# A change to a kernel

A Trainium2 kernel in Tile for eight cores. Each change is traced through the code before it is run; then its result is given, and at the end why.

## The reference

~~~python
import numpy as np
import jax
import jax.numpy as jnp
def _softmax(x, axis=-1):
    return jax.nn.softmax(x, axis=axis)
def _gelu(x):
    return jax.nn.gelu(x, approximate=True)
def _silu(x):
    return jax.nn.silu(x)
def _sigmoid(x):
    return jax.nn.sigmoid(x)
def _layernorm(x, axis=-1, eps=1e-05):
    m = jnp.mean(x, axis=axis, keepdims=True)
    v = jnp.var(x, axis=axis, keepdims=True)
    return (x - m) / jnp.sqrt(v + eps)
def _scatter_add(tgt, idx, src, axis=0):
    return tgt.at[idx].add(src)
def _segment_sum(src, seg, n):
    return jax.ops.segment_sum(src, seg, n)
kernel_name = 'mk_adj_resnorm_d2_adj_r2_282e44'
def setup_float32(seed: int=0):
    np.random.seed(seed)
    _w = jnp.asarray
    def _rec_inputs():
        import jax
        import jax.numpy as jnp
        _gk = jax.random.key(0)
        x = -0.0002928 + 1 * jax.random.normal(jax.random.fold_in(_gk, 1), (8, 1024, 128), jnp.float32)
        _a = jax.random.bernoulli(jax.random.fold_in(_gk, 2), 0.00390625, (1024, 1024))
        _a = jnp.logical_or(_a, jnp.swapaxes(_a, -1, -2))
        _a = jnp.logical_or(_a, jnp.eye(1024, dtype=bool))
        _af = _a.astype(jnp.float32)
        _af = _af * jax.random.uniform(jax.random.fold_in(_gk, 3), (1024, 1024), jnp.float32, 0.05, 1)
        adj = _af
        return (x, adj)
    x, adj = _rec_inputs()
    def _L0_gnn_setup():
        import jax, jax.numpy as jnp
        import numpy as np
        N = 2048
        NFEAT, NHID, NCLASS = (128, 256, 128)
        B = 4
        def _slconv(x, adj, S, W):
            support = jnp.einsum('bnf,fh->bnh', x, W)
            weighting = adj * S
            return jnp.einsum('nm,bmh->bnh', weighting, support)
        key = jax.random.key(0)
        ks = jax.random.split(key, 6)
        x = jax.random.normal(ks[0], (B, N, NFEAT), dtype=jnp.float32)
        adj = jax.random.uniform(ks[1], (N, N), dtype=jnp.float32)
        S = jnp.ones((N, N), dtype=jnp.float32)
        W1 = jax.random.normal(ks[2], (NFEAT, NHID), dtype=jnp.float32) / np.sqrt(NFEAT)
        W2 = jax.random.normal(ks[3], (NHID, 2 * NHID), dtype=jnp.float32) / np.sqrt(NHID)
        W3 = jax.random.normal(ks[4], (2 * NHID, NCLASS), dtype=jnp.float32) / np.sqrt(2 * NHID)
        return {'x': x, 'adj': adj, 'S': S, 'W1': W1, 'W2': W2, 'W3': W3}
    _L0_gnn_all = _L0_gnn_setup()
    _L0_gnn_in = {k: v for k, v in _L0_gnn_all.items() if k in ('W1', 'W2', 'W3')}
    del _L0_gnn_all
    def _L1_gnn_setup():
        import jax, jax.numpy as jnp
        import numpy as np
        B, T, D, H = (64, 1024, 128, 128)
        MAX_SKIP = 4
        def _lstm_last(Wih, Whh, bih, bhh, xs):
            N, _, Hd = xs.shape
            bias = bih + bhh
            def step(carry, x_t):
                h, c = carry
                g = x_t @ Wih.T + h @ Whh.T + bias
                i, f, gg, o = jnp.split(g, 4, axis=-1)
                c = jax.nn.sigmoid(f) * c + jax.nn.sigmoid(i) * jnp.tanh(gg)
                h = jax.nn.sigmoid(o) * jnp.tanh(c)
                return ((h, c), None)
            init = (jnp.zeros((N, Hd), xs.dtype), jnp.zeros((N, Hd), xs.dtype))
            (h_last, _), _ = jax.lax.scan(step, init, jnp.swapaxes(xs, 0, 1))
            return h_last
        key = jax.random.key(0)
        ks = jax.random.split(key, 8)
        s = 0.05
        x = jax.random.normal(ks[0], (B, T, D), jnp.float32)
        adj = jax.random.uniform(ks[1], (T, T), jnp.float32) / T
        Wg0 = jax.random.normal(ks[2], (D, H), jnp.float32) * s
        bg0 = jnp.zeros((H,), jnp.float32)
        Wg1 = jax.random.normal(ks[3], (H, H), jnp.float32) * s
        bg1 = jnp.zeros((H,), jnp.float32)
        Wih = jax.random.normal(ks[4], (MAX_SKIP, 4 * H, H), jnp.float32) * s
        Whh = jax.random.normal(ks[5], (MAX_SKIP, 4 * H, H), jnp.float32) * s
        bih = jax.random.normal(ks[6], (MAX_SKIP, 4 * H), jnp.float32) * s
        bhh = jax.random.normal(ks[7], (MAX_SKIP, 4 * H), jnp.float32) * s
        return dict(x=x, adj=adj, Wg0=Wg0, bg0=bg0, Wg1=Wg1, bg1=bg1, Wih=Wih, Whh=Whh, bih=bih, bhh=bhh)
    _L1_gnn_all = _L1_gnn_setup()
    _L1_gnn_in = {k: v for k, v in _L1_gnn_all.items() if k in ('Wg0', 'bg0', 'Wg1', 'bg1', 'Wih', 'Whh', 'bih', 'bhh')}
    del _L1_gnn_all
    return {'x': x, 'adj': adj, 'L0_gnn_W1': _L0_gnn_in['W1'], 'L0_gnn_W2': _L0_gnn_in['W2'], 'L0_gnn_W3': _L0_gnn_in['W3'], 'L1_gnn_Wg0': _L1_gnn_in['Wg0'], 'L1_gnn_bg0': _L1_gnn_in['bg0'], 'L1_gnn_Wg1': _L1_gnn_in['Wg1'], 'L1_gnn_bg1': _L1_gnn_in['bg1'], 'L1_gnn_Wih': _L1_gnn_in['Wih'], 'L1_gnn_Whh': _L1_gnn_in['Whh'], 'L1_gnn_bih': _L1_gnn_in['bih'], 'L1_gnn_bhh': _L1_gnn_in['bhh']}
def reference_float32(x, adj, L0_gnn_W1, L0_gnn_W2, L0_gnn_W3, L1_gnn_Wg0, L1_gnn_bg0, L1_gnn_Wg1, L1_gnn_bg1, L1_gnn_Wih, L1_gnn_Whh, L1_gnn_bih, L1_gnn_bhh):
    import jax
    import jax.numpy as jnp
    def _L0_gnn_ref(x, adj, S, W1, W2, W3):
        import jax, jax.numpy as jnp
        import numpy as np
        N = 2048
        NFEAT, NHID, NCLASS = (128, 256, 128)
        B = 4
        def _slconv(x, adj, S, W):
            support = jnp.einsum('bnf,fh->bnh', x, W)
            weighting = adj * S
            return jnp.einsum('nm,bmh->bnh', weighting, support)
        h = jax.nn.relu(_slconv(x, adj, S, W1))
        h = jax.nn.relu(_slconv(h, adj, S, W2))
        return _slconv(h, adj, S, W3)
    def _L1_gnn_ref(x, adj, Wg0, bg0, Wg1, bg1, Wih, Whh, bih, bhh):
        import jax, jax.numpy as jnp
        import numpy as np
        B, T, D, H = (64, 1024, 128, 128)
        MAX_SKIP = 4
        def _lstm_last(Wih, Whh, bih, bhh, xs):
            N, _, Hd = xs.shape
            bias = bih + bhh
            def step(carry, x_t):
                h, c = carry
                g = x_t @ Wih.T + h @ Whh.T + bias
                i, f, gg, o = jnp.split(g, 4, axis=-1)
                c = jax.nn.sigmoid(f) * c + jax.nn.sigmoid(i) * jnp.tanh(gg)
                h = jax.nn.sigmoid(o) * jnp.tanh(c)
                return ((h, c), None)
            init = (jnp.zeros((N, Hd), xs.dtype), jnp.zeros((N, Hd), xs.dtype))
            (h_last, _), _ = jax.lax.scan(step, init, jnp.swapaxes(xs, 0, 1))
            return h_last
        h = jax.nn.relu(jnp.einsum('ts,bsh->bth', adj, x @ Wg0 + bg0))
        h = jax.nn.relu(jnp.einsum('ts,bsh->bth', adj, h @ Wg1 + bg1))
        Bv, Tv, Hd = h.shape
        for p in range(1, MAX_SKIP + 1):
            nw = Tv // p
            wins = h[:, :nw * p, :].reshape(Bv * nw, p, Hd)
            last = _lstm_last(Wih[p - 1], Whh[p - 1], bih[p - 1], bhh[p - 1], wins)
            idx = jnp.arange(nw) * p + (p - 1)
            h = h.at[:, idx, :].set(last.reshape(Bv, nw, Hd))
        return h
    x = _layernorm(x + _L0_gnn_ref(x, adj, adj, L0_gnn_W1, L0_gnn_W2, L0_gnn_W3), axis=-1)
    x = _layernorm(x + _L1_gnn_ref(x, adj, L1_gnn_Wg0, L1_gnn_bg0, L1_gnn_Wg1, L1_gnn_bg1, L1_gnn_Wih, L1_gnn_Whh, L1_gnn_bih, L1_gnn_bhh), axis=-1)
    return x
_drawn_inputs = setup_float32
def setup_float32(seed=0):
    import zlib
    import numpy as np
    out = dict(_drawn_inputs(seed))
    spreads = {'L1_gnn_bg0': (0.0, 0.1), 'L1_gnn_bg1': (0.0, 0.487)}
    factors = {'L1_gnn_Whh': 8.0, 'L1_gnn_bih': 3.003, 'L1_gnn_bhh': 3.059}
    for name, (base, spread) in spreads.items():
        noise = np.random.default_rng([zlib.crc32(name.encode()), seed]).standard_normal(out[name].shape)
        drawn = base * np.exp(spread * noise) if base else spread * noise
        out[name] = jnp.asarray(drawn.astype(out[name].dtype))
    for name, factor in factors.items():
        out[name] = (out[name] * factor).astype(out[name].dtype)
    return out
def setup_inputs():
    return {k: jnp.asarray(v).astype(jnp.bfloat16) for k, v in setup_float32(0).items()}
def reference(**inputs):
    out = reference_float32(**{k: v.astype(jnp.float32) for k, v in inputs.items()})
    return jax.tree.map(lambda v: v.astype(jnp.bfloat16), out)
~~~

## The kernel

This version passes the check below.

~~~python
from contextlib import ExitStack
import concourse.bass as bass
import concourse.tile as tile
from concourse import mybir
from concourse.replica_groups import get_cc_xor_peer_info
ENG = mybir.EngineType
BF = mybir.dt.bfloat16
F32 = mybir.dt.float32
ACT = mybir.ActivationFunctionType
ALU = mybir.AluOpType
PSUM = bass.MemoryType.PSUM
P = 128
EPS = 1e-5
STREAMS = ((0, 384), (384, 768), (768, 1024))
GATES = (1, 0, 3, 2)
def input_shard_spec():
    return {"x": (("core_a", "core_b", "hbm"), None, None)}
def kernel(tc, ins, outs):
    nc = tc.nc
    out = outs[0]
    x, adj = ins["x"], ins["adj"]
    with (
        tc.tile_pool(name="const", bufs=1) as const,
        tc.tile_pool(name="work", bufs=2) as work,
        tc.tile_pool(name="cell", bufs=4) as cell,
    ):
        ones = const.tile([P, 512], BF, name="ones")
        nc.vector.memset(ones[:], 1.0)
        xs = const.tile([P, 8, P], BF, name="xs")
        nc.scalar.dma_start(out=xs[:], in_=x[0].rearrange("(t p) f -> p t f", p=P))
        w1 = const.tile([P, 256], BF, name="w1")
        nc.scalar.dma_start(out=w1[:], in_=ins["L0_gnn_W1"][:, :])
        at = const.tile([P, 8, 1024], BF, name="at")
        wt = const.tile([P, 8, 1024], BF, name="wt")
        for nt in range(8):
            nc.sync.dma_start_transpose(
                out=at[:, :, nt * P:(nt + 1) * P], in_=adj[nt * P:(nt + 1) * P, :]
            )
        w2 = const.tile([P, 2, 512], BF, name="w2")
        nc.sync.dma_start(out=w2[:], in_=ins["L0_gnn_W2"].rearrange("(k p) h -> p k h", p=P))
        w3 = const.tile([P, 4, P], BF, name="w3")
        nc.sync.dma_start(out=w3[:], in_=ins["L0_gnn_W3"].rearrange("(k p) h -> p k h", p=P))
        wg = []
        for l in range(2):
            t = const.tile([P, P], BF, name=f"wg{l}")
            nc.sync.dma_start(out=t[:], in_=ins[f"L1_gnn_Wg{l}"][:, :])
            wg.append(t)
        bg0 = const.tile([P, P], BF, name="bg0")
        nc.sync.dma_start(out=bg0[:], in_=ins["L1_gnn_bg0"].rearrange("(o h) -> o h", o=1).to_broadcast([P, P]))
        bg1_all = const.tile([P, P], BF, name="bg1_all")
        nc.sync.dma_start(out=bg1_all[:], in_=ins["L1_gnn_bg1"].rearrange("(o h) -> o h", o=1).to_broadcast([P, P]))
        wihT = const.tile([P, 1, 2048], BF, name="wihT")
        whhT = const.tile([P, 1, 1536], BF, name="whhT")
        nc.sync.dma_start_transpose(out=wihT[:], in_=ins["L1_gnn_Wih"].rearrange("s g h -> (s g) h"))
        nc.sync.dma_start_transpose(out=whhT[:], in_=ins["L1_gnn_Whh"][1:4].rearrange("s g h -> (s g) h"))
        bias = const.tile([P, 2048], BF, name="bias")
        nc.gpsimd.memset(bias[:], 0.0)
        nc.sync.dma_start(out=bias[0:1, :], in_=ins["L1_gnn_bih"].rearrange("(o s) g -> o (s g)", o=1))
        nc.sync.dma_start(out=bias[1:2, :], in_=ins["L1_gnn_bhh"].rearrange("(o s) g -> o (s g)", o=1))
        mhalf = const.tile([P, 8], F32, name="mhalf")
        nc.vector.memset(mhalf[:], -0.5)
        frac = const.tile([P, 1], BF, name="frac")
        nc.vector.memset(frac[:], 1.0 / P)
        ident = const.tile([P, P], BF, name="ident")
        nc.gpsimd.memset(ident[:], 1.0)
        nc.gpsimd.affine_select(
            out=ident[:], in_=ident[:], pattern=[[-1, P]], base=0, channel_multiplier=1,
            compare_op=ALU.is_equal, fill=0.0,
        )
        warm = work.tile([P, 1], BF, name="warm")
        nc.scalar.activation(warm[:], ones[:, 0:1], ACT.Sigmoid)
        early = const.tile([P, 2, 2, P], BF, name="early")
        late = const.tile([P, 3, 2, P], BF, name="late")
        mine = [early[:], late[:, 0], late[:, 1], late[:, 2]]
        every = [const.tile([P, 8, 2, 2, P], BF, name="every0")]
        every += [const.tile([P, 8, 2, P], BF, name=f"every{i}") for i in range(1, 4)]
        def centered(t, k, name):
            s = work.tile([P, k], F32, name="s" + name)
            for i in range(0, k, 2):
                nc.vector.tensor_reduce(
                    out=s[:, i:i + 2], in_=t[:, i:i + 2, :], axis=mybir.AxisListType.X, op=ALU.add, negate=True
                )
            nc.vector.tensor_scalar_mul(out=s[:], in0=s[:], scalar1=1.0 / P)
            c = const.tile([P, k, P], BF, name="c" + name)
            nc.gpsimd.tensor_tensor(
                out=c[:], in0=t[:], in1=s[:].rearrange("p (k o) -> p k o", o=1).to_broadcast([P, k, P]), op=ALU.add
            )
            return c
        yb = const.tile([P, 1024], BF, name="yb")
        sq = const.tile([P, 1024], BF, name="sq")
        u0 = const.tile([P, 8, P], BF, name="u0")
        rstd = const.tile([P, 8], F32, name="rstd")
        toss = const.tile([P, 2], F32, name="toss")
        h0T = const.tile([P, 1024], BF, name="h0T")
        u1 = const.tile([P, 8, P], BF, name="u1")
        x1T = const.tile([P, 1024], BF, name="x1T")
        epst = const.tile([P, 1], F32, name="epst")
        nc.vector.memset(epst[:], EPS)
        cmat = const.tile([P, P + 1], BF, name="cmat")
        nc.gpsimd.memset(cmat[:, P:], 1.0 / P)
        nc.gpsimd.tensor_scalar(out=cmat[:, :P], in0=ident[:], scalar1=1.0 / P, scalar2=None, op0=ALU.subtract)
        H = const.tile([P, 1024], BF, name="H")
        last = const.tile([P, 256], BF, name="last")
        psum = ExitStack()
        banks = psum.enter_context(tc.tile_pool(name="banks", bufs=8, space=PSUM))
        if True:
            free = [banks.tile([P, 512], F32, name="bank") for _ in range(8)]
            a2p = [[free.pop(0) for nh in range(2)] for c in range(2)]
            def mm():
                free.append(free.pop(0))
                return free[-1]
            def take():
                return free.pop(0)
            ps = mm()
            for i in range(8):
                nc.tensor.matmul(ps[:], lhsT=ones[:, :P], rhs=ones[:], start=True, stop=True)
            h1 = const.tile([P, 8, 256], BF, name="h1")
            def layer2(i):
                for nh in range(i // 4 + 1):
                    hi = min(i + 1, nh * 4 + 4)
                    for c in range(2):
                        nc.tensor.matmul(
                            a2p[c][nh][:, :hi * P - nh * 512], lhsT=h1[:, i, c * P:(c + 1) * P],
                            rhs=wt[:, i, nh * 512:hi * P], start=i == nh * 4, stop=i == 7, skip_group_check=True,
                        )
                    if nh == i // 4:
                        for mt in range(i):
                            for c in range(2):
                                nc.tensor.matmul(
                                    a2p[c][nh][:, i * P - nh * 512:(i + 1) * P - nh * 512],
                                    lhsT=h1[:, mt, c * P:(c + 1) * P], rhs=wt[:, mt, i * P:(i + 1) * P],
                                    start=False, stop=False, skip_group_check=True,
                                )
            manual = ExitStack()
            manual.enter_context(tc.manual_schedule(engines={ENG.PE, ENG.Activation, ENG.DVE, ENG.Pool, ENG.SP}))
            a1s = [None] * 8
            def layer1(nt):
                ns = slice(nt * P, (nt + 1) * P)
                nc.vector.tensor_tensor(out=wt[:, :, ns], in0=at[:, :, ns], in1=at[:, :, ns], op=ALU.mult)
                ps = mm()
                for mt in range(8):
                    nc.tensor.matmul(ps[:, :P], lhsT=xs[:, mt, :], rhs=wt[:, mt, ns], start=mt == 0, stop=mt == 7)
                a1s[nt] = work.tile([P, P], BF, name="a1")
                nc.scalar.activation(a1s[nt][:], ps[:, :P], ACT.Copy)
            def expand1(nt):
                ps = mm()
                nc.tensor.matmul(ps[:, :256], lhsT=a1s[nt][:], rhs=w1[:], start=True, stop=True)
                nc.scalar.activation(h1[:, nt, :], ps[:, :256], ACT.Relu)
            xT = const.tile([P, 512], BF, name="xT")
            xcT = const.tile([P, 512], BF, name="xcT")
            def turn():
                ps = mm()
                for mt in range(4):
                    nc.tensor.matmul(ps[:, mt * P:(mt + 1) * P], lhsT=xs[:, mt, :], rhs=ident[:], start=True, stop=True)
                nc.scalar.activation(xT[:], ps[:], ACT.Copy)
            def center():
                ps = mm()
                nc.tensor.matmul(ps[:], lhsT=cmat[:, :P], rhs=xT[:], start=True, stop=True)
                nc.scalar.activation(xcT[:], ps[:], ACT.Copy)
            for nt in range(8):
                layer1(nt)
                if nt == 0:
                    turn()
                if nt:
                    expand1(nt - 1)
                if nt == 1:
                    center()
                if nt > 1:
                    layer2(nt - 2)
            expand1(7)
            layer2(6)
            layer2(7)
            xc = centered(xs[:, 4:8, :], 4, "x")
            w3c = centered(w3, 4, "w")
            s3 = const.tile([P, 8, P], BF, name="s3")
            a2 = const.tile([P, 2, 1024], BF, name="a2")
            h2 = const.tile([P, 4, 1024], BF, name="h2")
            def evac_relu(eng, out, ps):
                if eng:
                    nc.vector.tensor_scalar_max(out=out, in0=ps, scalar1=0.0)
                else:
                    nc.scalar.activation(out, ps, ACT.Relu)
            def evac(eng, out, ps):
                if eng:
                    nc.vector.tensor_copy(out=out, in_=ps)
                else:
                    nc.scalar.activation(out, ps, ACT.Copy)
            def hidden(nh, hcs):
                ns = slice(nh * 512, nh * 512 + 512)
                for hc in hcs:
                    ps = mm()
                    for k in range(2):
                        nc.tensor.matmul(ps[:], lhsT=w2[:, k, hc * P:(hc + 1) * P], rhs=a2[:, k, ns], start=k == 0, stop=k == 1)
                    evac_relu(hc % 2, h2[:, hc, ns], ps[:])
            def support(nh):
                ps = mm()
                for q in range(4):
                    nt = nh * 4 + q
                    for k in range(4):
                        nc.tensor.matmul(
                            ps[:, q * P:(q + 1) * P], lhsT=h2[:, k, nt * P:(nt + 1) * P], rhs=w3c[:, k, :],
                            start=k == 0, stop=k == 3,
                        )
                evac(1 - nh, s3[:, nh * 4:nh * 4 + 4, :], ps[:].rearrange("p (a b) -> p a b", a=4))
            def aggregate(pt, lhs, w, lo, hi, mts, start=False):
                for mt in mts:
                    nc.tensor.matmul(
                        pt, lhsT=lhs[:, mt, :], rhs=w[:, mt, lo:hi], start=start and mt == 0, stop=mt == 7,
                        skip_group_check=True,
                    )
            for nh in range(2):
                for c in range(2):
                    evac(c, a2[:, c, nh * 512:nh * 512 + 512], a2p[c][nh][:])
            free += [t for pair in a2p for t in pair]
            hidden(0, range(4))
            hidden(1, range(4))
            support(0)
            support(1)
            nc.scalar.activation(toss[:, 0:1], s3[:, 4, 0:1], ACT.Sqrt, bias=epst[:], scale=0.0)
        yp = [None] * 4
        def third(nh, m0):
            for g in range(2):
                q = nh * 2 + g
                if m0 == 0:
                    yp[q] = mm()[:, :256]
                    for i in range(2 * nh):
                        nc.tensor.matmul(
                            yp[q][:, i * P:i * P + P], lhsT=xc[:, q * 2 + i - 4, :], rhs=ident[:], start=i == 0, stop=False,
                            skip_group_check=True,
                        )
                aggregate(yp[q], s3, wt, q * 256, q * 256 + 256, range(m0, m0 + 4), start=nh == 0)
        def squares(q):
            qs = slice(q * 256, q * 256 + 256)
            nc.scalar.activation(sq[:, qs], yp[q] if q > 1 else yb[:, qs], ACT.Square)
        def plain(eng, q):
            qs = slice(q * 256, q * 256 + 256)
            if q < 2:
                nc.vector.tensor_tensor(out=yb[:, qs], in0=yp[q], in1=xcT[:, qs], op=ALU.add)
            else:
                evac(eng, yb[:, qs], yp[q])
        def scale(nh):
            ts = slice(nh * 4, nh * 4 + 4)
            vp = mm()
            for q in range(4):
                lo = nh * 512 + q * P
                nc.tensor.matmul(vp[:, q:q + 1], lhsT=sq[:, lo:lo + P], rhs=frac[:], start=True, stop=True)
            nc.scalar.activation(rstd[:, ts], vp[:, :4], ACT.Sqrt, bias=epst[:])
            nc.vector.reciprocal(out=rstd[:, ts], in_=rstd[:, ts])
        def first_weights(nh):
            ps = mm()
            for q in range(4):
                lo = nh * 512 + q * P
                nc.tensor.matmul(ps[:, q * P:(q + 1) * P], lhsT=yb[:, lo:lo + P], rhs=wg[0][:], start=True, stop=True)
            for q in range(4):
                nt = nh * 4 + q
                nc.vector.scalar_tensor_tensor(
                    out=u0[:, nt, :], in0=ps[:, q * P:(q + 1) * P], scalar=rstd[:, nt:nt + 1], in1=bg0[:],
                    op0=ALU.mult, op1=ALU.add,
                )
        row = nc.dram_tensor("rstd_row", [1024], F32)
        rstd_all = const.tile([P, 1024], F32, name="rstd_all")
        def residual():
            nc.sync.dma_start(out=row[:].rearrange("(t p) -> p t", p=P), in_=rstd[:])
            nc.sync.dma_start(out=rstd_all[:], in_=row[:].rearrange("(o n) -> o n", o=1).to_broadcast([P, 1024]))
            nc.gpsimd.tensor_tensor(out=x1T[:], in0=yb[:], in1=rstd_all[:], op=ALU.mult)
        third(0, 0)
        third(0, 4)
        plain(1, 0)
        squares(0)
        plain(1, 1)
        squares(1)
        third(1, 0)
        scale(0)
        first_weights(0)
        third(1, 4)
        squares(2)
        squares(3)
        plain(0, 2)
        plain(1, 3)
        hp = [None] * 4
        def first(nh, m0, m1):
            for mt in range(m0, m1):
                for g in range(2):
                    q = nh * 2 + g
                    if mt == 0:
                        hp[q] = mm()[:, :256]
                    aggregate(hp[q], u0, at, q * 256, q * 256 + 256, (mt,), start=True)
        up = [None] * 4
        def rectify(nh):
            for g in range(2):
                q = nh * 2 + g
                evac_relu(g, h0T[:, q * 256:q * 256 + 256], hp[q])
        def second_weights(nh):
            for g in range(2):
                q = nh * 2 + g
                up[q] = mm()
                for i in range(2):
                    nt = q * 2 + i
                    nc.tensor.matmul(
                        up[q][:, i * P:i * P + P], lhsT=h0T[:, nt * P:(nt + 1) * P], rhs=wg[1][:], start=True, stop=True
                    )
                nc.vector.tensor_tensor(
                    out=u1[:, q * 2:q * 2 + 2, :], in0=up[q][:, :256].rearrange("p (a b) -> p a b", a=2),
                    in1=bg1_all[:].rearrange("p (o h) -> p o h", o=1).to_broadcast([P, 2, P]), op=ALU.add,
                )
        first(0, 0, 4)
        scale(1)
        first_weights(1)
        residual()
        nc.scalar.activation(toss[:, 1:2], rstd[:, 4:5], ACT.Sigmoid)
        first(1, 0, 4)
        first(0, 4, 8)
        rectify(0)
        first(1, 4, 7)
        second_weights(0)
        first(1, 7, 8)
        rectify(1)
        sp = [None] * 3
        def second(i, m0):
            lo, hi = STREAMS[i]
            if m0 == 0:
                sp[i] = take() if i == 2 else mm()
            aggregate(sp[i][:, :hi - lo], u1, at, lo, hi, range(m0, m0 + 4), start=m0 == 0)
        def settle(i, eng):
            lo, hi = STREAMS[i]
            evac_relu(eng, H[:, lo:hi], sp[i][:, :hi - lo])
        slots = [(1, 0, q * 256, 256, {}) for q in range(4)]
        for p in (2, 3, 4):
            parts = STREAMS if p > 2 else [(q * 256, q * 256 + 256) for q in range(4)]
            states = [{} for _ in parts]
            slots += [(p, t, lo // p, hi // p - lo // p, st) for t in range(p) for (lo, hi), st in zip(parts, states)]
        last_slot = len(slots) - 1
        gate = [None] * len(slots)
        held = [None] * len(slots)
        tmp = [{} for _ in slots]
        def columns(i):
            p, t, w0, nw, _ = slots[i]
            return H[:, p * w0 + t:p * w0 + t + p * (nw - 1) + 1:p]
        def biases(i, first=True):
            p, t, w0, nw, _ = slots[i]
            if p == 1:
                held[i] = pair = [take() for _ in range(2)]
                view = pair[0].rearrange("p (a b) -> p a b", a=2)
                gate[i] = ([None, view[:, 0, :], view[:, 1, :], pair[1][:, :256]], view)
            else:
                held[i] = [take()]
                view = held[i][0].rearrange("p (a b) -> p a b", a=4)[:, :, :nw]
                gate[i] = ([view[:, s, :] for s in range(4)], view[:, 0 if t else 1:3, :])
            if first:
                for s in (0, 1, 2, 3)[t == 0:]:
                    bias_of(i, s)
        def bias_of(i, s):
            p, t, w0, nw, _ = slots[i]
            col = (p - 1) * 512 + GATES[s] * P
            nc.tensor.matmul(
                gate[i][0][s], lhsT=bias[:, col:col + P], rhs=ones[:, :nw], start=s == (t == 0) or (p == 1 and s == 3),
                stop=False, skip_group_check=True,
            )
        def inputs(i):
            p, t, w0, nw, _ = slots[i]
            late = held[i] is None
            if late:
                biases(i, False)
            for s in (0, 1, 2, 3)[t == 0:]:
                if late:
                    bias_of(i, s)
                col = (p - 1) * 512 + GATES[s] * P
                nc.tensor.matmul(
                    gate[i][0][s], lhsT=wihT[:, 0, col:col + P], rhs=columns(i), start=False, stop=t == 0,
                    skip_group_check=True,
                )
        def carried(i):
            p, t, w0, nw, st = slots[i]
            if t:
                for s in range(4):
                    col = (p - 2) * 512 + GATES[s] * P
                    nc.tensor.matmul(
                        gate[i][0][s], lhsT=whhT[:, 0, col:col + P], rhs=st["h"], start=False, stop=True,
                        skip_group_check=True,
                    )
        PARTED = 3
        def gates(i, before=None):
            p, t, w0, nw, _ = slots[i]
            sg = tmp[i]["sg"] = cell.tile([P, 3, 256], BF, name="sg")
            gg = tmp[i]["gg"] = cell.tile([P, 256], BF, name="gg")
            first = 0 if t else 1
            most = 2 if p >= PARTED else 3
            nc.scalar.activation(sg[:, first:most, :nw], gate[i][1][:, :most - first, :], ACT.Sigmoid)
            if before is not None:
                squash(before)
            nc.scalar.activation(gg[:, :nw], gate[i][0][3], ACT.Tanh)
            if most == 3:
                free.extend(held[i])
        def output_gate(i):
            p, t, w0, nw, _ = slots[i]
            if p >= PARTED:
                nc.scalar.activation(tmp[i]["sg"][:, 2, :nw], gate[i][0][2], ACT.Sigmoid)
                free.extend(held[i])
        def products(i):
            p, t, w0, nw, st = slots[i]
            sg, gg = tmp[i]["sg"], tmp[i]["gg"]
            c = tmp[i]["c"] = cell.tile([P, 256], BF, name="c")
            if t:
                fc = tmp[i]["fc"] = cell.tile([P, 256], BF, name="fc")
                ig = tmp[i]["ig"] = cell.tile([P, 256], BF, name="ig")
                nc.vector.tensor_tensor(out=fc[:, :nw], in0=sg[:, 0, :nw], in1=st["c"], op=ALU.mult)
                nc.vector.tensor_tensor(out=ig[:, :nw], in0=sg[:, 1, :nw], in1=gg[:, :nw], op=ALU.mult)
            else:
                nc.vector.tensor_tensor(out=c[:, :nw], in0=sg[:, 1, :nw], in1=gg[:, :nw], op=ALU.mult)
            st["c"] = c[:, :nw]
        def total(i):
            p, t, w0, nw, st = slots[i]
            if t:
                fc, ig = tmp[i]["fc"], tmp[i]["ig"]
                nc.vector.tensor_tensor(out=tmp[i]["c"][:, :nw], in0=fc[:, :nw], in1=ig[:, :nw], op=ALU.add)
        def squash(i):
            nw = slots[i][3]
            tmp[i]["tc"] = cell.tile([P, 256], BF, name="tc_")
            nc.scalar.activation(tmp[i]["tc"][:, :nw], tmp[i]["c"][:, :nw], ACT.Tanh)
        def output(i):
            p, t, w0, nw, st = slots[i]
            if t < p - 1:
                h = cell.tile([P, 256], BF, name="h")
                st["h"] = dst = h[:, :nw]
            else:
                dst = last[:, w0:w0 + nw] if p == 4 else columns(i)
            nc.vector.tensor_tensor(out=dst, in0=tmp[i]["sg"][:, 2, :nw], in1=tmp[i]["tc"][:, :nw], op=ALU.mult)
        zs, msq, fin, mvs = [None] * 3, [None] * 3, [None] * 6, [None] * 6
        def group(t, g):
            v = t[:].rearrange("p (a j q) -> p a q j", a=2, q=4)
            return v[:, :, 2, :] if g == 2 else v[:, g, 0:2, :]
        def quads(t, half):
            return t[:, half * 512:half * 512 + 512].rearrange("p (j q) -> p q j", q=4)
        def add_first(g):
            zs[g] = z = cell.tile([P, 2, 2, P], BF, name="z")
            nc.gpsimd.tensor_tensor(out=z[:, 0], in0=group(H, g), in1=group(x1T, g), op=ALU.add)
        def square_first(g):
            z = zs[g]
            nc.gpsimd.tensor_tensor(out=z[:, 1], in0=z[:, 0], in1=z[:, 0], op=ALU.mult)
        PARTS = ((0, 0), (96, 0), (160, 32))
        def spans(g):
            return [(w, 96) for w, _ in PARTS] if g == 2 else [(0, P), (P, P)]
        def rows_first(g):
            z = zs[g][:, 0].rearrange("p b c -> p (b c)")
            fin[g] = take()
            for r, (w, k) in enumerate(spans(g)):
                nc.tensor.matmul(
                    fin[g][:k, r * (P + 1):(r + 1) * (P + 1)], lhsT=z[:, w:w + k], rhs=cmat[:], start=True, stop=True
                )
        def squares_first(g):
            z = zs[g][:, 1].rearrange("p b c -> p (b c)")
            msq[g] = take() if g == 2 else fin[g][:, 500:]
            for r, (w, k) in enumerate(spans(g)):
                nc.tensor.matmul(
                    msq[g][:k, r:r + 1], lhsT=z[:, w:w + k], rhs=cmat[:, P:], start=True, stop=True
                )
        def row_view(g):
            return fin[g][:, :3 * (P + 1)].rearrange("p (r c) -> p r c", r=3)
        def variance_first(g):
            mvs[g] = cell.tile([P, 4], F32, name="mv")
            k, n = (96, 3) if g == 2 else (P, 2)
            mv, mean = mvs[g][:k, :n], row_view(g)[:k, :n, P]
            nc.vector.tensor_copy(out=mv, in_=mean)
            yield
            nc.vector.tensor_tensor(out=mv, in0=mv, in1=mean, op=ALU.mult)
            yield
            nc.vector.scalar_tensor_tensor(
                out=mv, in0=msq[g][:k, :n], scalar=EPS, in1=mv, op0=ALU.add, op1=ALU.subtract
            )
            yield
        def power(i, k):
            mv = mvs[i][:P if i < 2 else 96, :k]
            nc.gpsimd.tensor_tensor(out=mv, in0=mv, in1=mhalf[:P if i < 2 else 96, :k], op=ALU.pow)
        def scale_first(g):
            nc.vector.tensor_tensor(
                out=early[:, g], in0=row_view(g)[:, 0:2, :P],
                in1=mvs[g][:, :2].rearrange("p (a o) -> p a o", o=1).to_broadcast([P, 2, P]), op=ALU.mult,
            )
            free.append(fin[g])
        def scale_third(last_part):
            if last_part:
                nc.scalar.activation(late[:96, 2, 0, :], row_view(2)[:96, 2, :P], ACT.Copy, scale=mvs[2][:96, 2:3])
            else:
                nc.vector.tensor_tensor(
                    out=late[:96, 0:2, 0, :], in0=row_view(2)[:96, 0:2, :P],
                    in1=mvs[2][:96, :2].rearrange("p (a o) -> p a o", o=1).to_broadcast([96, 2, P]), op=ALU.mult,
                )
        def prepare(k):
            fin[3 + k] = take()
            nc.vector.memset(fin[3 + k][:96, P:P + 1], (P * EPS) ** 0.5)
        def rows_last(k):
            w, ps = PARTS[k][0], fin[3 + k]
            nc.tensor.matmul(ps[:96, :P], lhsT=x1T[:, 4 * w + 3:4 * (w + 96):4], rhs=cmat[:, :P], start=True, stop=False)
            nc.tensor.matmul(ps[:96, :P], lhsT=last[:, w:w + 96], rhs=cmat[:, :P], start=False, stop=True)
        def variance_last(k):
            mvs[3 + k] = cell.tile([P, 4], F32, name="mv")
            sq = cell.tile([P, P + 1], BF, name="sq")
            nc.scalar.activation(
                sq[:96], fin[3 + k][:96, :P + 1], ACT.Square, scale=P ** -0.5, accum_out=mvs[3 + k][:96, 0:1]
            )
        def scale_last(k):
            nc.vector.tensor_scalar_mul(out=late[:96, k, 1, :], in0=fin[3 + k][:96, :P], scalar1=mvs[3 + k][:96, 0:1])
        def late_piece(k, lo, hi):
            w = PARTS[k][0]
            to = out.rearrange("r (w q) f -> w r q f", q=4)[w + lo:w + hi, :, 2:4]
            return late[lo:hi, k], every[1 + k][lo:hi], to
        def early_piece(half):
            return early[:, half], every[0][:, :, half], early_out[half]
        early_out = [out[:, h * 512:h * 512 + 512].rearrange("r (w q) f -> w r q f", q=4)[:, :, 0:2] for h in range(2)]
        PIECES = [early_piece(0), early_piece(1), late_piece(0, 0, 48), late_piece(0, 48, 96),
                  late_piece(1, 0, 48), late_piece(1, 48, 96), late_piece(2, 32, 96)]
        LOCAL = len(PIECES)
        def keep_early():
            nc.sync.dma_start(out=out[0].rearrange("(h w q) f -> w h q f", h=2, q=4)[:, :, 0:2], in_=early[:])
        def keep_late():
            nc.sync.dma_start(
                out=out[0, :768].rearrange("(k w q) f -> w k q f", k=2, q=4)[:, :, 2:4], in_=late[:96, 0:2]
            )
        def fetch(n):
            _, there, to = PIECES[n]
            cc.wait_inc(cc.sems[n], 80, acquire=[there[:, 1:8]])
            nc.sync.dma_start(out=to[:, 1:8], in_=there[:, 1:8])
        def send(pieces, engines=(ENG.Pool,), then=None):
            for arm in tc.SwitchCoreId(list(engines)):
                rk = arm.logical % 8
                if rk == 0:
                    if 0 in pieces:
                        cc.wait_entry_barrier(synchronizes=[t[:] for t in every])
                    if then:
                        then()
                    continue
                peer = get_cc_xor_peer_info(arm.logical, rk, node_id_4=arm.node_id_4)
                for n in pieces:
                    here, there, _ = PIECES[n]
                    cc.remote_dma(
                        there[:, rk], here, remote_sem=cc.sems[n], pid=peer.peer_pid,
                        routing_id=peer.peer_routing_id, dma_engine_mask=peer.peer_dma_mask, local_sem=cc.sems[LOCAL],
                    )
                if len(PIECES) - 1 in pieces:
                    cc.wait_inc(
                        cc.sems[LOCAL], len(PIECES) * bin(peer.peer_dma_mask).count("1"),
                        acquire_for_writing=[early[:], late[:]], block_collective=True,
                    )
        def fetch_late():
            for n in (2, 3, 4, 5, 6):
                fetch(n)
            nc.sync.dma_start(out=PIECES[6][2][:, 0], in_=PIECES[6][0])
        biases(0)
        second(0, 0)
        second_weights(1)
        second(1, 0)
        second(0, 4)
        settle(0, 1)
        second(1, 4)
        settle(1, 0)
        inputs(0)
        inputs(1)
        inputs(2)
        second(2, 0)
        v = [variance_first(g) for g in range(3)]
        final = ExitStack()
        order = [0, 1, 2, 4, 5, 3, 6, 8, 7] + list(range(9, len(slots)))
        sooner = {10: [12, 13, 14], 11: [15], 12: [16, 17], 19: [21, 22, 23], 20: [24], 21: [25, 26]}
        behind = {1: [4], 2: [5], 4: [3], 5: [6], 3: [8, 9], 6: [7], 8: [10], 7: [11],
                  10: [12], 11: [13], 12: [14], 13: [15], 14: [16, 17], 15: [18], 16: [19], 17: [20],
                  19: [21], 20: [22], 21: [23], 22: [24], 23: [25, 26], 24: [27], 25: [28], 27: [29, 30], 28: [31],
                  29: [32]}
        first = (8, 19)
        between = ()
        ready = set()
        def carry(i):
            if i not in ready:
                ready.add(i)
                carried(i)
        for n, i in enumerate(order):
            carry(i)
            gates(i, order[n - 1] if i in between else None)
            products(i)
            if i == 31:
                next(v[2])
                power(2, 3)
            if i == last_slot:
                rows_last(0)
            vs = {24: v[0], 26: v[1], 30: v[2]}.get(i)
            if i:
                if i not in between:
                    squash(order[n - 1])
                output_gate(i)
                if i == last_slot:
                    variance_last(0)
                    power(3, 1)
                if vs:
                    next(vs)
                if i in first:
                    total(i)
                output(order[n - 1])
                if vs and i < 30:
                    next(vs)
            if i not in first:
                total(i)
            if i == 2:
                settle(2, 1)
                free.extend(sp[2:])
            if i == 30:
                next(vs)
                carry(order[n + 1])
                squares_first(2)
            elif vs:
                next(vs)
            if i == 27:
                scale_first(0)
            if i == 28:
                scale_first(1)
            if i in (30, 31):
                prepare(i - 30)
                if i == 31:
                    prepare(2)
            if i in behind:
                carry(order[n + 1])
            for j in sooner.get(i, ()):
                biases(j)
            for j in behind.get(i, ()):
                inputs(j)
            if i == 1:
                second(2, 4)
            if i == 20:
                cc = final.enter_context(
                    tc.collective(replica_groups=[list(range(8))], shared_outs=[t[:] for t in every], sems=8)
                )
                add_first(0)
                square_first(0)
            if i == 21:
                add_first(1)
                square_first(1)
            if i == 23:
                rows_first(0)
                squares_first(0)
            if i == 24:
                power(0, 2)
                rows_first(1)
            if i == 25:
                squares_first(1)
            if i == 26:
                power(1, 2)
            if i == 26:
                add_first(2)
            if i == 27:
                send([0], (ENG.Pool, ENG.SP), lambda: fetch(0))
            if i == 27:
                square_first(2)
            if i == 28:
                keep_early()
                send([1], (ENG.Pool, ENG.SP), lambda: fetch(1))
            if i == 29:
                rows_first(2)
            if i == 32:
                rows_last(1)
        squash(last_slot)
        variance_last(1)
        power(4, 1)
        scale_third(False)
        output(last_slot)
        rows_last(2)
        scale_third(True)
        scale_last(0)
        send([2, 3])
        variance_last(2)
        power(5, 1)
        scale_last(1)
        keep_late()
        send([4, 5])
        scale_last(2)
        send([6], (ENG.Pool, ENG.SP), fetch_late)
        final.close()
        manual.close()
        psum.close()
~~~

## The check

Each version is built for the chip and then run in the instruction-level simulator with its race detector on. The run must end, and the outputs must be finite and agree with the reference within bounds. A version can fail by a data race, a semaphore race, a deadlock, NaN or inf, wrong values, a read of memory that it has not written, or a refusal by the build. The simulator fills memory that was never written with NaN and refuses most reads of bytes that still belong to an earlier tile. Tile gives a tile its slot at its first write; tiles of one tag take their slots in the order in which the code first writes them, while other ready work may be reordered; a deadlock over slots is found when the kernel is built. The race detector takes semaphore waits and drains, with what follows from them, as order. Queue order serves between TensorE's matmuls and transposes, except in the row-tile case below; on another engine it does not order a compute instruction's write after an earlier compute instruction's read, whatever the distance. It also counts as data races, when nothing orders them, two engines on one PSUM bank and 32-partition quadrant, reads included; two matmuls from different row tiles of one tiling mode into one bank and quadrant; and two Pool instructions in which different Q7 cores both read or both write the same 16 partitions, the cores being counted from each operand's start partition. A wait on an engine's compute instruction covers its earlier compute instructions. Most reads of SBUF or PSUM bytes last written under another tensor's name are refused, padding included.

## Change 1, to the kernel above

~~~diff
--- before.py
+++ after.py
@@ -559,9 +559,9 @@
         second(2, 0)
         v = [variance_first(g) for g in range(3)]
         final = ExitStack()
-        order = [0, 1, 2, 4, 5, 3, 6, 8, 7] + list(range(9, len(slots)))
+        order = [0, 1, 2, 4, 5, 6, 3, 8, 7] + list(range(9, len(slots)))
         sooner = {10: [12, 13, 14], 11: [15], 12: [16, 17], 19: [21, 22, 23], 20: [24], 21: [25, 26]}
-        behind = {1: [4], 2: [5], 4: [3], 5: [6], 3: [8, 9], 6: [7], 8: [10], 7: [11],
+        behind = {1: [4], 2: [5], 4: [3], 5: [6], 6: [8], 3: [7, 9], 8: [10], 7: [11],
                   10: [12], 11: [13], 12: [14], 13: [15], 14: [16, 17], 15: [18], 16: [19], 17: [20],
                   19: [21], 20: [22], 21: [23], 22: [24], 23: [25, 26], 24: [27], 25: [28], 27: [29, 30], 28: [31],
                   29: [32]}
~~~

### Trace

1. The diff has two hunks' worth of lines in one hunk.
 - `order`: slots 3 and 6 change places, giving 0, 1, 2, 4, 5, 6, 3, 8, 7, 9, ... It touches H, the cell tags and the free list of eight banks.
 - `behind`: `5: [6], 3: [8, 9], 6: [7]` becomes `5: [6], 6: [8], 3: [7, 9]`. It moves `inputs(8)` one trip earlier in the code order and places `inputs(7)` under slot 3, next to `inputs(9)`.

2. Slot numbering from `slots`. p=1 gives 0..3, 256 columns each. p=2, t=0 gives 4..7 with w0 = 0, 128, 256, 384 and nw = 128; t=1 gives 8..11. So `columns(6)` is H[:, 512:767:2] and `columns(7)` is H[:, 768:1023:2]. `columns(3)` is H[:, 768:1024], and output(3) writes that range in place, since t = p-1 = 0 makes `dst` equal `columns(i)`.

3. Does the bank list run dry? At loop entry: 8 - 2 (biases(0)) - 2 - 2 (inputs 1, 2) - 1 (sp[2]) = 1 free.
 - i=0: +2 = 3. i=1: +2, inputs(4) -1 = 4. i=2: +2, +1 from sp[2], inputs(5) -1 = 6.
 - i=4: +1, inputs(3) -2 = 5. i=5: +1, inputs(6) -1 = 5.
 - i=6: +1, inputs(8) -1 = 5. i=3: +2, inputs(7) and inputs(9) -2 = 5. i=8: +1, inputs(10) -1 = 5.

 The count returns to 5, the same as the old order reaches, so `take()` never meets an empty list here.

4. Does the tag "c", with bufs=4, tie itself in a knot? First writes run c0, c1, c2, c4, c5, c6, c3, c8, c7. At c8 the holders are c4, c5, c6, c3. The last reader of c4 is `fc` in products(8), emitted ahead of total(8), so a slot opens. At c7 the holders are c8, c5, c6, c3; c5 and c6 wait for slots 9 and 10. c3 is last read by squash(3), emitted at n=7, one trip before products(7). That slot is released without any later instruction. The "h" tag holds h4, h5, h6, h7, exactly four, with the next at slot 12. No cycle shows.

5. Do the recurrent operands exist in time? At i=3 (n=6), `carry(order[n + 1])` runs carried(8). It needs `st["h"]` from slot 4, set by output(4) at n=4, and gate[8], opened by inputs(8) at n=5. The `stop=True` matmul follows the input matmuls, so slot 8 is complete. At i=7, carried(9) uses slot 5's h, written at n=5. inputs(8) itself reads odd columns of 0:256, written by output(0) at n=1. Each closes by those trip numbers.

6. Is H final for each moved input read? `output(order[n - 1])` runs in trip n, ahead of the `behind` loop.
 - n=4, i=5: inputs(6) reads 512:767:2; output(2) ran at n=3. Good.
 - n=6, i=3: the trip emits output(6), then `behind[3]` = [7, 9]. inputs(9) reads odd columns of 256:512, from output(1) at n=2. Good.
 - inputs(7) reads H[:, 768:1023:2]. The writers so far are settle(2) at n=2 only. output(3) is emitted at n=7, when i=8 and order[n-1] = 3.

 In the old order, i=3 was n=5, and i=6 at n=6 emitted output(3) before `behind[6]` = [7]. That precedence is now reversed.

7. What does the machine do with that reversal? The dependency is taken from the emitted order, so the `wihT` matmuls of slot 7 wait on settle(2), and the write in output(3) waits for them as a write after read. The access is ordered, and the bytes were written under the name H, so neither a race nor an unwritten read follows. Slot 7's gates simply receive the rectified output of `second` in place of the p=1 cell's output, in all 128 windows.

8. How far does it reach? products(7) makes a wrong c, output(7) a wrong h; slot 11 consumes both through `st` and writes H[:, 769:1024:2]. p=3 and p=4 then read those columns, and rows whose index is 1 mod 4 stay partly visible through `group` of the first norm. A p=1 cell output lies inside (-1, 1) and is signed, whereas the rectified aggregate is nonnegative and carries a bias of spread 0.487; the `Whh` factor of 8 amplifies a wrong h. The change to those rows is of the size of the signal, not of bf16 rounding.

9. Weighing: banks, cell slots and carried states hold. The one fault is the stale read of H by inputs(7), certain on every schedule because it lies in the emitted order. The values stay finite, so the forecast is a run that ends and disagrees with the reference, mainly in rows from 769 upward.

Verdict before the run: it gives wrong values (chance of passing: 4 in 100).

### Result

The version gave wrong values.

~~~text
AssertionError: relative error 4.880451e-02 > 2e-2
assert 0.048804513407120845 < 0.02
~~~

## Trying a fix

Step 6 found it: relative error 4.880451e-02 against the bound 2e-2 is `inputs(7)` reading H before `output(3)`. The repair must emit `inputs(7)` after `output(3)` and before `gates(7)`; only trip 8's `behind` entry does so while keeping the new `order` and the earlier `inputs(8)`.

~~~diff
--- before.py
+++ after.py
@@ -562,5 +562,5 @@
         order = [0, 1, 2, 4, 5, 6, 3, 8, 7] + list(range(9, len(slots)))
         sooner = {10: [12, 13, 14], 11: [15], 12: [16, 17], 19: [21, 22, 23], 20: [24], 21: [25, 26]}
-        behind = {1: [4], 2: [5], 4: [3], 5: [6], 6: [8], 3: [7, 9], 8: [10], 7: [11],
+        behind = {1: [4], 2: [5], 4: [3], 5: [6], 6: [8], 3: [9], 8: [7, 10], 7: [11],
                   10: [12], 11: [13], 12: [14], 13: [15], 14: [16, 17], 15: [18], 16: [19], 17: [20],
                   19: [21], 20: [22], 21: [23], 22: [24], 23: [25, 26], 24: [27], 25: [28], 27: [29, 30], 28: [31],
~~~

Trip 8 emits `squash(3)` and `output(3)` before its `behind` loop, so slot 7 reads final columns, and `gates(7)` follows in the next trip. The free banks go 5, 6 after slot 3, then 5 after slot 8, so none is lacking. `carried(8)` and `carried(9)` still find their gates and h. The bank rotation differs slightly, but every bank is released before it is taken. The remaining risk, a hidden second fault, is small. Chance of passing: 95 in 100.

The patched version passed the check.

The run confirms that `inputs(7)` behind slot 8 suffices; it does not isolate the error's path, and the patched version was not run on a chip. The patch cures the fault. It gives up a trip of lead: the input matmuls of slot 7 are now emitted at n=7, just before `gates(7)`. Putting slot 3 back ahead of slot 6 in `order` alone would not do: `3: [7, 9]` would then emit `inputs(7)` at n=5, still before output(3) at n=6.

"the earlier `inputs(8)`" is false: it is emitted at n=5 before and after the change. "Trip 8" must be read as the trip of slot 8, which is n=7; the trip n=8 emits `gates(7)` before its `behind` entry and would be too late.

## Why change 1 failed

Tile takes dependencies from the order of emission, so the late write waits for the early read and no race arises. The rule comes from the loop: trip n emits `output(order[n - 1])` ahead of its `behind` entries. Before the change, `6: [7]` came in the trip that had just emitted output(3).

A chip would compute the same wrong result, since the wrong order is in the program; not run.

The trace in hindsight. The forecast was right, by the right cause. Steps 6 and 7 decided it. One false statement: step 1 says the edit "moves `inputs(8)` one trip earlier in the code order"; the trip is unchanged, n=5, under i=3 before and i=6 after. inputs(9) moves from n=5 to n=6, and inputs(7) stays at n=6, so it is output(3) that moved, from n=6 to n=7. The bank counts of step 3 recount correctly for the failing version; the patched version differs in holding 6 free banks after slot 3. The result is one figure above the bound; it does not test what step 8 says of the size of the error in single rows.

To carry over. When a hand-written schedule is permuted, list for each slot the trip in which its deferred output is emitted and check that every read that needs that output is emitted after it, because Tile orders a read emitted too early without complaint.
